# A change to a kernel

A Trainium2 kernel in Tile for eight cores. Each change is traced through the code before it is run; then its result is given, and at the end why.

## The inputs

From the reference program:

~~~python
kernel_name = 'mk_prb_d1_jaxref_r4_e9536c'
_drawn_inputs = setup_float32
def setup_float32(seed: int=0):
    np.random.seed(seed)
    _w = jnp.asarray
    def _L0_attn_setup():
        import jax, jax.numpy as jnp
        import numpy as np
        D_MODEL = 256
        N_HEADS = 16
        D_HEAD = D_MODEL // N_HEADS
        B, T = (2, 512)
        EPS = 1e-05
        key = jax.random.key(0)
        ks = jax.random.split(key, 5)
        s = 1.0 / np.sqrt(D_MODEL)
        return {'x': jax.random.normal(ks[0], (B, T, D_MODEL), dtype=jnp.float32), 'W_q': jax.random.normal(ks[1], (D_MODEL, D_MODEL), dtype=jnp.float32) * s, 'W_k': jax.random.normal(ks[2], (D_MODEL, D_MODEL), dtype=jnp.float32) * s, 'W_v': jax.random.normal(ks[3], (D_MODEL, D_MODEL), dtype=jnp.float32) * s, 'W_o': jax.random.normal(ks[4], (D_MODEL, D_MODEL), dtype=jnp.float32) * s, 'gn_weight': jnp.ones((D_MODEL,), dtype=jnp.float32), 'gn_bias': jnp.zeros((D_MODEL,), dtype=jnp.float32)}
    _L0_attn_in = _L0_attn_setup()
    def _L0_ffn_setup():
        import jax, jax.numpy as jnp
        import numpy as np
        D, H, O, E, TOPK = (256, 1024, 256, 8, 2)
        B, L = (2, 512)
        ROUTE_SCALE = 1.0
        key = jax.random.key(0)
        ks = jax.random.split(key, 7)
        gb = float(np.sqrt(6.0 / (E + D)))
        return {'x': jax.random.normal(ks[0], (B, L, D), dtype=jnp.float32), 'gate_w': jax.random.uniform(ks[1], (E, D), jnp.float32, -gb, gb), 'gate_b': jnp.zeros((E,), jnp.float32), 'w1': jax.random.normal(ks[2], (E, D, H), jnp.float32) * 0.02, 'b1': jnp.zeros((E, H), jnp.float32), 'w2': jax.random.normal(ks[3], (E, H, O), jnp.float32) * 0.02, 'b2': jnp.zeros((E, O), jnp.float32)}
    _L0_ffn_in = _L0_ffn_setup()
    _d = {'L0_attn_x': _L0_attn_in['x'], 'L0_attn_W_q': _L0_attn_in['W_q'], 'L0_attn_W_k': _L0_attn_in['W_k'], 'L0_attn_W_v': _L0_attn_in['W_v'], 'L0_attn_W_o': _L0_attn_in['W_o'], 'L0_attn_gn_weight': _L0_attn_in['gn_weight'], 'L0_attn_gn_bias': _L0_attn_in['gn_bias'], 'L0_ffn_gate_w': _L0_ffn_in['gate_w'], 'L0_ffn_gate_b': _L0_ffn_in['gate_b'], 'L0_ffn_w1': _L0_ffn_in['w1'], 'L0_ffn_b1': _L0_ffn_in['b1'], 'L0_ffn_w2': _L0_ffn_in['w2'], 'L0_ffn_b2': _L0_ffn_in['b2']}
    _x0 = _d['L0_attn_x']
    _d['L0_attn_x'] = jax.random.normal(jax.random.fold_in(jax.random.key(0), 1), (4, 1024, 256), dtype=_x0.dtype)
    del _x0
    return _d
def setup_float32(seed=0):
    import zlib
    import numpy as np
    out = dict(_drawn_inputs(seed))
    spreads = {'L0_attn_gn_weight': (1.0, 0.2),
     'L0_attn_gn_bias': (0.0, 0.1),
     'L0_ffn_gate_b': (0.0, 0.721),
     'L0_ffn_b1': (0.0, 0.474),
     'L0_ffn_b2': (0.0, 0.1)}
    factors = {}
    for name, (base, spread) in spreads.items():
        noise = np.random.default_rng([zlib.crc32(name.encode()), seed]).standard_normal(out[name].shape)
        drawn = base * np.exp(spread * noise) if base else spread * noise
        out[name] = jnp.asarray(drawn.astype(out[name].dtype))
    for name, factor in factors.items():
        out[name] = (out[name] * factor).astype(out[name].dtype)
    return out
def setup_inputs():
    return {k: jnp.asarray(v).astype(jnp.bfloat16) for k, v in setup_float32(0).items()}
~~~

## The kernel

This version passes the check below.

~~~python
import math
from contextlib import ExitStack
import ml_dtypes
import numpy as np
from concourse import bass, mybir
from concourse.libnrt import PhysicalAddress, logical_to_physical_core_id, get_dma_mask_from_physical
BF = mybir.dt.bfloat16
F32 = mybir.dt.float32
OP = mybir.AluOpType
ACTF = mybir.ActivationFunctionType
ET = mybir.EngineType
EPS = 1e-5
NE, H = 8, 1024
def input_shard_spec():
    return {"L0_attn_x": (("core_a", "core_b"), "hbm", None)}
def _tables():
    h = np.arange(16)
    lng = np.log(1.0 - 2.0 ** (-5.0 - h.astype(np.float64)))
    p = np.arange(128)
    f = {}
    hp = np.stack([p // 16, 8 + p // 16], 1)
    f["lng"] = lng[hp]
    f["nlng"] = -lng[hp]
    tok = (np.arange(4)[None, :] * 128 + p[:, None]).astype(np.float64)
    f["dktok"] = np.exp(-tok[:, :, None] * lng[None, None, :]).reshape(128, 64)
    f["par"] = np.stack([(p // 16) % 2 == 0, (p // 16) % 2 == 1], 1).astype(np.float64)
    bd = (p[:, None] // 16 == p[None, :] // 16).astype(np.float64)
    f["bd"] = bd
    f["sid"] = (np.arange(8)[None, :] * 128 + p[:, None]).astype(np.float64)
    f["bd32"] = bd / 32.0
    f["bdg"] = np.concatenate([bd * np.exp(512 * lng[hp[:, g]])[:, None] for g in range(2)], 1)
    off, cols, n = {}, [], 0
    for k, v in f.items():
        off[k] = (n, n + v.shape[1])
        n += v.shape[1]
        cols.append(v)
    fp = np.concatenate(cols, 1).astype(np.float32)
    b = {}
    b["ident"] = np.eye(128)
    b["caus"] = (p[:, None] <= p[None, :]).astype(np.float64)
    b["tri"] = (p[:, None] < p[None, :]).astype(np.float64)
    b["tokp"] = 2 * np.stack([np.stack([np.full(128, 128.0 * t), p], 1) for t in range(4)], 1).reshape(128, 8)
    boff, bcols, n = {}, [], 0
    for k, v in b.items():
        boff[k] = (n, n + v.shape[1])
        n += v.shape[1]
        bcols.append(v)
    return fp, off, np.concatenate(bcols, 1).astype(ml_dtypes.bfloat16), boff
def kernel(tc, ins, outs):
    nc = tc.nc
    ctx = ExitStack()
    with ctx:
        _body(ctx, tc, nc, ins, outs[0])
def _peer(arm, r):
    k = logical_to_physical_core_id(arm.logical - arm.logical % 8 + r, arm.node_id_4)
    pa = PhysicalAddress.from_phys(k, node_id=arm.node_id_4)
    return pa, get_dma_mask_from_physical(arm.pa.phys, pa.phys)
def _body(ctx, tc, nc, ins, out):
    fp, fo, bp, bo = _tables()
    cp = ctx.enter_context(tc.sbuf_pool(name="const", bufs=1))
    wk = ctx.enter_context(tc.sbuf_pool(name="work", bufs=3))
    ps = ctx.enter_context(tc.psum_pool(name="ps", bufs=1))
    F16 = mybir.dt.float16
    def bank(name, tag, shape=(128, 512), dt=F32):
        return ps.tile(list(shape), dt, name=name, tag=tag, bufs=2 if tag == "b" else 1)
    sin = cp.tile([128, 2, 128], BF, name="sin")
    ssend = cp.tile([128, 2, 128], BF, name="ssend")
    zsend = cp.tile([128, 2, 128], BF, name="zsend")
    stin = cp.tile([128, 4], F32, name="stin")
    st = cp.tile([128, 4], F32, name="st")
    gat = cp.tile([128, 4, 8, 256], BF, name="gat")
    ot = cp.tile([128, 4, 256], BF, name="ot")
    cc = ctx.enter_context(tc.collective(
        replica_groups=[list(range(8))], sems=6, shared_outs=[sin[:], stin[:], gat[:]]))
    ctx.enter_context(tc.manual_schedule(engines={ET.PE, ET.Activation, ET.DVE, ET.Pool, ET.SP}))
    fdr = nc.inline_tensor(fp, name="ftab")
    bdr = nc.inline_tensor(bp, name="btab")
    xs = cp.tile([128, 4, 256], BF, name="xs")
    xd = ins["L0_attn_x"][0].rearrange("(t p) d -> p t d", p=128)
    for i in range(2):
        nc.sync.dma_start(out=xs[:, 2 * i:2 * i + 2], in_=xd[:, 2 * i:2 * i + 2])
    cb = cp.tile([128, bp.shape[1]], BF, name="cb")
    nc.scalar.dma_start(out=cb[:], in_=bdr[:, :])
    vg = cp.tile([16, 128], BF, name="vg")
    nc.scalar.dma_start(out=vg[:], in_=ins["L0_ffn_gate_w"][:, :].rearrange("e (c p) -> (e c) p", p=128))
    wn = cp.tile([128, 4, 2, 256], BF, name="wn")
    gb = cp.tile([128, 8], BF, name="gb")
    cf = cp.tile([128, fp.shape[1]], F32, name="cf")
    def loadw(en, i):
        k = "L0_attn_W_" + "qkvo"[i]
        en.dma_start(out=wn[:, i], in_=ins[k][:, :].rearrange("(m p) d -> p m d", p=128))
    loadw(nc.sync, 1)
    loadw(nc.sync, 2)
    nc.scalar.dma_start(out=gb[:], in_=ins["L0_ffn_gate_b"][:].unsqueeze(0).to_broadcast([128, 8]))
    nc.scalar.preload_act_table_set("natural_log_exp_and_others")
    loadw(nc.scalar, 3)
    loadw(nc.sync, 0)
    nc.sync.dma_start(out=cf[:], in_=fdr[:, :])
    B = lambda k: cb[:, bo[k][0]:bo[k][1]]
    F = lambda k: cf[:, fo[k][0]:fo[k][1]]
    ident = B("ident")
    vn = cp.tile([128, 128], BF, name="vn")
    nc.vector.memzero(vn[:])
    it = cp.tile([128, 512], F32, name="it")
    dq = cp.tile([128, 2, 512], F32, name="dq")
    dk = cp.tile([128, 2, 512], F32, name="dk")
    iota8 = cp.tile([128, 8], F32, name="iota8")
    io2 = cp.tile([128, 1024], F16, name="io2")
    for k, r0, nr in [("L0_ffn_b1", 0, 64), ("L0_ffn_b2", 64, 16)]:
        nc.gpsimd.dma_start(out=vn[r0:r0 + nr, :], in_=ins[k][:, :].rearrange("e (c p) -> (e c) p", p=128))
    for k, r0 in [("L0_attn_gn_weight", 96), ("L0_attn_gn_bias", 98)]:
        nc.gpsimd.dma_start(out=vn[r0:r0 + 2, :], in_=ins[k][:].rearrange("(c p) -> c p", p=128))
    nc.gpsimd.iota(it[:], pattern=[[1, 512]], base=0, channel_multiplier=0, allow_small_or_imprecise_dtypes=True)
    nc.gpsimd.iota(iota8[:], pattern=[[1, 8]], base=0, channel_multiplier=0, allow_small_or_imprecise_dtypes=True)
    nc.gpsimd.iota(io2[:], pattern=[[2, 1024]], base=0, channel_multiplier=0, allow_small_or_imprecise_dtypes=True)
    w1 = cp.tile([128, NE, 2, H], BF, name="w1")
    w2 = cp.tile([128, NE, 8, 256], BF, name="w2")
    def loade(es):
        for e in es:
            nc.sync.dma_start(out=w1[:, e], in_=ins["L0_ffn_w1"][e].rearrange("(k p) h -> p k h", p=128))
            nc.sync.dma_start(out=w2[:, e], in_=ins["L0_ffn_w2"][e].rearrange("(c p) o -> p c o", p=128))
    loade(range(4))
    ones = cp.tile([128, 128], BF, name="ones")
    nc.vector.memset(ones[:], 1.0)
    eps = cp.tile([128, 1], F32, name="eps")
    nc.vector.memset(eps[:], EPS)
    M = cp.tile([128, 6, 8], BF, name="M")
    nc.vector.memzero(M[:])
    ge = cp.tile([128, 8, 9], F32, name="ge")
    nc.vector.memzero(ge[:])
    vp = cp.tile([128, 4, 8, 3, 16], BF, name="vp")
    nc.gpsimd.memzero(vp[:])
    nc.gpsimd.memzero(zsend[:])
    xg = cp.tile([128, 2, 1536], BF, name="xg")
    nc.gpsimd.memzero(xg[:, :, 1024:1536])
    yg = cp.tile([128, 2, 1536], BF, name="yg")
    nc.gpsimd.memzero(yg[:, :, 0:512])
    yes = []
    for i in range(2):
        yes.append(cp.tile([128, 2, 512], BF, name="ye%d" % i))
        nc.gpsimd.memzero(yes[i][:])
    wz = cp.tile([128, 512], BF, name="wz")
    nc.vector.memzero(wz[:])
    def warm(n, tag="y"):
        pw = bank("warm", tag)
        for _ in range(n):
            nc.tensor.matmul(pw[:], lhsT=wz[:, 0:128], rhs=wz[:], start=True, stop=True, skip_group_check=True)
    warm(6)
    bs = cp.tile([128, 4, 6], F32, name="bs")
    mv = cp.tile([128, 4, 2], F32, name="mv")
    rstd = cp.tile([128, 4], F32, name="rstd")
    xn = cp.tile([128, 4, 256], BF, name="xn")
    xT = cp.tile([128, 2, 512], BF, name="xT")
    xnT = cp.tile([128, 2, 512], BF, name="xnT")
    wT = cp.tile([128, 4, 2, 256], BF, name="wT")
    A_, V_ = nc.scalar.copy, nc.vector.tensor_copy
    def turn(src, dst, i, cpy):
        pt = bank("ptx", "b", (128, 2, 256), BF)
        for k in range(2):
            for t in range(2):
                nc.tensor.transpose(pt[:, k, t * 128:(t + 1) * 128], src[:, 2 * i + t, k * 128:(k + 1) * 128], ident)
        cpy(out=dst[:, :, i * 256:(i + 1) * 256], in_=pt[:])
    def turnw(i, tag):
        pt = bank("pt", tag, (128, 2, 256), BF)
        for m in range(2):
            for k in range(2):
                nc.tensor.transpose(pt[:, k, m * 128:(m + 1) * 128], wn[:, i, m, k * 128:(k + 1) * 128], ident)
        A_(out=wT[:, i], in_=pt[:])
    for t in range(4):
        nc.vector.bn_stats(out=bs[:, t], in_=xs[:, t])
    for t in range(4):
        nc.vector.bn_aggr(out=mv[:, t], in_=bs[:, t])
    pvg = bank("pvg", "s0", (128, 16), BF)
    turn(xs, xT, 0, A_)
    nc.tensor.transpose(pvg[:], vg[:], ident[0:16, 0:16])
    gwT = cp.tile([128, 8, 2], BF, name="gwT")
    A_(out=gwT[:], in_=pvg[:].rearrange("p (e k) -> p e k", k=2))
    turn(xs, xT, 1, V_)
    nc.scalar.activation(out=rstd[:], in_=mv[:, :, 1], func=ACTF.Ln, bias=eps[:])
    nc.scalar.activation(out=rstd[:], in_=rstd[:], func=ACTF.Exp, scale=-0.5)
    gw = gwT[:].rearrange("p e k -> p k e")
    pl = bank("pl", "y", (128, 5, 8))
    for k in range(2):
        nc.tensor.matmul(pl[:, 4], lhsT=ones[:], rhs=gw[:, k], start=k == 0, stop=k == 1)
    for t in range(4):
        for k in range(2):
            nc.tensor.matmul(pl[:, t], lhsT=xT[:, k, t * 128:(t + 1) * 128], rhs=gw[:, k], start=k == 0, stop=k == 1)
    def norm(t):
        nc.vector.tensor_scalar(out=xn[:, t], in0=xs[:, t], scalar1=mv[:, t, 0:1], scalar2=rstd[:, t:t + 1],
                                op0=OP.subtract, op1=OP.mult)
    def decay(g):
        nc.scalar.activation(out=dq[:, g], in_=it[:], func=ACTF.Exp, scale=F("lng")[:, g:g + 1])
        nc.scalar.activation(out=dk[:, g], in_=it[:], func=ACTF.Exp, scale=F("nlng")[:, g:g + 1])
    norm(0)
    decay(0)
    turnw(0, "s0")
    turnw(1, "s1")
    lg = cp.tile([128, 4, 8], F32, name="lg")
    lm = cp.tile([128, 4, 8], F32, name="lm")
    G = cp.tile([128, 8], F32, name="G")
    bc = lambda ap: ap.unsqueeze(2).to_broadcast([128, 4, 8])
    V_(out=G[:], in_=pl[:, 4])
    nc.vector.tensor_mul(out=lm[:], in0=G[:].unsqueeze(1).to_broadcast([128, 4, 8]), in1=bc(mv[:, :, 0]))
    norm(1)
    nc.vector.tensor_sub(out=lg[:], in0=pl[:, 0:4], in1=lm[:])
    turn(xn, xnT, 0, A_)
    norm(2)
    nc.vector.tensor_mul(out=lg[:], in0=lg[:], in1=bc(rstd[:]))
    norm(3)
    turn(xn, xnT, 1, A_)
    turnw(2, "s2")
    nc.vector.tensor_add(out=lg[:], in0=lg[:], in1=gb[:].unsqueeze(1).to_broadcast([128, 4, 8]))
    m8 = cp.tile([128, 4, 8], F32, name="m8")
    i8 = cp.tile([128, 4, 8], mybir.dt.uint16, name="i8")
    for t in range(4):
        nc.vector.max(out=m8[:, t], in_=lg[:, t])
    for t in range(4):
        nc.vector.max_index(out=i8[:, t], in_max=m8[:, t], in_values=lg[:, t])
    i8f = cp.tile([128, 8], F32, name="i8f")
    nc.vector.tensor_tensor(out=i8f[:, 0:8:2], in0=i8[:, :, 0], in1=i8[:, :, 1], op=OP.min)
    nc.vector.tensor_tensor(out=i8f[:, 1:8:2], in0=i8[:, :, 0], in1=i8[:, :, 1], op=OP.max)
    oh = cp.tile([128, 8, 8], F32, name="oh")
    gt = cp.tile([128, 8, 8], F32, name="gt")
    io_b = iota8[:].unsqueeze(1).to_broadcast([128, 8, 8])
    i8_b = i8f[:].unsqueeze(2).to_broadcast([128, 8, 8])
    nc.vector.tensor_tensor(out=oh[:], in0=io_b, in1=i8_b, op=OP.is_equal)
    Mp = cp.tile([128, 4, 8], BF, name="Mp")
    nc.vector.tensor_add(out=M[:, 1:5], in0=oh[:, 0:8:2], in1=oh[:, 1:8:2])
    nc.vector.tensor_tensor(out=gt[:], in0=io_b, in1=i8_b, op=OP.is_gt)
    nc.vector.tensor_add(out=Mp[:], in0=gt[:, 0:8:2], in1=gt[:, 1:8:2])
    ex = cp.tile([128, 4, 8], F32, name="ex")
    sm = cp.tile([128, 4], F32, name="sm")
    rt = cp.tile([128, 4, 10], BF, name="rt")
    tid = cp.tile([128, 8], F32, name="tid")
    prs = cp.tile([128, 8, 10], F32, name="prs")
    gm = cp.tile([128, 8, 8], F32, name="gm")
    gs = cp.tile([128, 8], F32, name="gs")
    PT = cp.tile([128, 8, 512], BF, name="PT")
    def gates():
        nc.vector.tensor_sub(out=ex[:], in0=lg[:], in1=bc(m8[:, :, 0]))
        nc.scalar.activation(out=ex[:], in_=ex[:], func=ACTF.Exp)
        nc.vector.reduce_sum(out=sm[:], in_=ex[:], axis=mybir.AxisListType.X)
        nc.vector.reciprocal(out=sm[:], in_=sm[:])
        V_(out=rt[:, :, 0:2], in_=B("tokp").rearrange("p (t s) -> p t s", s=2))
        nc.vector.tensor_mul(out=rt[:, :, 2:10], in0=ex[:], in1=bc(sm[:]))
        nc.vector.tensor_tensor(out=ge[:, :, 0:8], in0=F("sid").unsqueeze(2).to_broadcast([128, 8, 8]),
                                in1=pps[:, 0].unsqueeze(1).to_broadcast([128, 8, 8]), op=OP.is_ge)
    def slots():
        pr = bank("pr", "b", (128, 8, 10))
        for b in range(8):
            for t in range(4):
                nc.tensor.matmul(pr[:, b], lhsT=P[:, t, b * 128:(b + 1) * 128], rhs=rt[:, t], start=t == 0, stop=t == 3,
                                 skip_group_check=True)
        V_(out=prs[:], in_=pr[:])
        nc.vector.tensor_add(out=tid[:], in0=prs[:, :, 0], in1=prs[:, :, 1])
        nc.vector.tensor_sub(out=gm[:], in0=ge[:, :, 0:8], in1=ge[:, :, 1:9])
        nc.vector.tensor_mul(out=gm[:], in0=gm[:], in1=prs[:, :, 2:10])
        nc.vector.reduce_sum(out=gs[:], in_=gm[:], axis=mybir.AxisListType.X)
    def ptab(b):
        nc.vector.tensor_scalar(out=PT[:, b], in0=io2[:, 0:512], scalar1=tid[:, b:b + 1], scalar2=gs[:, b:b + 1],
                                op0=OP.is_equal, op1=OP.mult)
    qd = cp.tile([128, 2, 512], BF, name="qd")
    qp = cp.tile([128, 2, 4, 2, 128], BF, name="qp")
    kd = cp.tile([128, 2, 512], BF, name="kd")
    kt = cp.tile([128, 4, 256], BF, name="kt")
    pqk = {}
    def proj(i, g, tag):
        pq = pqk[i, g] = bank("pqk", tag)
        for k in range(2):
            nc.tensor.matmul(pq[:], lhsT=wT[:, i, k, g * 128:(g + 1) * 128], rhs=xnT[:, k], start=k == 0, stop=k == 1)
    def qout(g):
        nc.vector.scalar_tensor_tensor(out=qd[:, g], in0=pqk[0, g][:], scalar=0.25, in1=dq[:, g], op0=OP.mult, op1=OP.mult)
    def qpar(g):
        for par in range(2):
            nc.vector.tensor_scalar(
                out=qp[:, g, :, par], in0=qd[:, g].rearrange("p (c i) -> p c i", c=4),
                scalar1=F("par")[:, par:par + 1], scalar2=None, op0=OP.mult)
    def kout(g):
        nc.vector.tensor_mul(out=kd[:, g], in0=pqk[1, g][:], in1=dk[:, g])
    pkvs = {}
    kr = cp.tile([128, 4, 256], BF, name="kr")
    def kvproj(t, tag):
        pkv = bank("pkv", tag, (128, 2, 256))
        for k in range(2):
            nc.tensor.matmul(pkv[:], lhsT=xnT[:, k, t * 128:(t + 1) * 128], rhs=wT[:, 1:3, k, :], start=k == 0, stop=k == 1)
        A_(out=vp[:, t, :, 0:3:2, :], in_=pkv[:, 1].rearrange("p (r q d) -> p r q d", q=2, d=16))
        A_(out=kr[:, t], in_=pkv[:, 0])
        nc.gpsimd.tensor_mul(out=kt[:, t].rearrange("p (h d) -> p h d", h=16),
                             in0=kr[:, t].rearrange("p (h d) -> p h d", h=16),
                             in1=F("dktok")[:, t * 16:(t + 1) * 16].unsqueeze(2).to_broadcast([128, 16, 16]))
    proj(0, 0, "b")
    proj(1, 0, "b")
    proj(0, 1, "d")
    pp = bank("pp", "s3", (128, 6, 8))
    nc.tensor.matmul(pp[:], lhsT=B("tri"), rhs=M[:], start=True, stop=False, skip_group_check=True)
    for t in range(4):
        nc.tensor.matmul(pp[:, t + 2:6], lhsT=ones[:], rhs=M[:, t + 1:t + 2].to_broadcast([128, 4 - t, 8]),
                         start=False, stop=False, skip_group_check=True)
    for t in range(4):
        nc.tensor.matmul(pp[:, 0:5], lhsT=ones[:], rhs=Mp[:, t:t + 1].to_broadcast([128, 5, 8]),
                         start=False, stop=t == 3, skip_group_check=True)
    proj(1, 1, "y")
    for t in range(4):
        kvproj(t, "s%d" % (t % 3))
    pv = bank("pv", "s1", (128, 128), BF)
    nc.tensor.transpose(pv[:], vn[:], ident)
    vT = cp.tile([128, 128], F32, name="vT")
    pps = cp.tile([128, 6, 8], F32, name="pps")
    V_(out=pps[:], in_=pp[:])
    sl = cp.tile([128, 8], F32, name="sl")
    sd = cp.tile([128, 2, 4], F32, name="sd")
    slm = cp.tile([128, 4, 2, 8], F32, name="slm")
    nc.vector.tensor_mul(out=slm[:], in0=oh[:].rearrange("p (t s) e -> p t s e", s=2),
                         in1=pps[:, 1:5].unsqueeze(2).to_broadcast([128, 4, 2, 8]))
    nc.vector.reduce_sum(out=sl[:], in_=slm[:].rearrange("p t s e -> p (t s) e"), axis=mybir.AxisListType.X)
    nc.vector.scalar_tensor_tensor(out=sd[:, 0], in0=sl[:, 0:8:2], scalar=-1.0, in1=sl[:, 1:8:2], op0=OP.mult, op1=OP.subtract)
    nc.vector.tensor_sub(out=sd[:, 1], in0=sl[:, 1:8:2], in1=sl[:, 0:8:2])
    pgs = [bank("pg%d" % i, "s%d" % i) for i in range(4)]
    P = cp.tile([128, 4, 1024], BF, name="P")
    yT = cp.tile([128, 2, 512], BF, name="yT")
    P2 = yT[:].rearrange("p a b -> p (a b)")
    ad = wk.tile([128, 3, 1024], F16, name="ad", tag="hT", bufs=2)
    regs = cp.tile([1, 2, 8], mybir.dt.int32, name="regs")
    for t in range(3):
        if t == 1:
            A_(out=vT[:], in_=pv[:])
        nc.scalar.activation(out=ad[:, t], in_=io2[:], func=ACTF.Abs, bias=sd[:, 0, t:t + 1])
    for h in range(2):
        hs_ = slice(h * 512, h * 512 + 512)
        nc.vector.tensor_scalar(out=P[:, 3, hs_], in0=io2[:, hs_], scalar1=0.5, scalar2=sl[:, 6:7], op0=OP.mult, op1=OP.is_equal)
        nc.vector.tensor_scalar(out=P2[:, hs_], in0=io2[:, hs_], scalar1=0.5, scalar2=sl[:, 7:8], op0=OP.mult, op1=OP.is_equal)
        nc.vector.tensor_scalar(out=regs[:, h], in0=pps[0:1, 5 * h], scalar1=float(h), scalar2=1024.0 - 512 * h,
                                op0=OP.max, op1=OP.min)
        nc.vector.tensor_add(out=P[:, 3, hs_], in0=P[:, 3, hs_], in1=P2[:, hs_])
    clamp = "the vector engine clamps the loaded offsets to 0..1024 and counts to 1..512"
    srs = {}
    def counts(et, en):
        ns = nc.values_load_multi_w_load_instructions(regs[0:1, 1], engines=(et,), min_val=1, max_val=512,
                                                      skip_runtime_bounds_check_because=clamp)[1]
        srs[et] = [en.shape_register(e) for e in range(8)]
        for e in range(0, 8, 4):
            en.move_shape(srs[et][e:e + 4], [[(1, n)] for n in ns[e:e + 4]])
    def firsts(et, e0):
        return nc.values_load_multi_w_load_instructions(regs[0:1, 0, e0:8], engines=(et,), min_val=0, max_val=1024,
                                                        skip_runtime_bounds_check_because=clamp)[1]
    counts(ET.PE, nc.tensor)
    offs = [0] + list(firsts(ET.Pool, 1))
    for n_, t in enumerate((3, 0, 1, 2)):
        if t < 3:
            nc.vector.tensor_scalar(out=P[:, t], in0=ad[:, t], scalar1=sd[:, 1, t:t + 1], scalar2=None, op0=OP.is_equal)
        for i in range(4):
            nc.tensor.matmul(pgs[i][:], lhsT=xn[:, t, i % 2 * 128:(i % 2 + 1) * 128],
                             rhs=P[:, t, i // 2 * 512:(i // 2 + 1) * 512], start=n_ == 0, stop=n_ == 3)
    decay(1)
    counts(ET.Activation, nc.scalar)
    counts(ET.DVE, nc.vector)
    off7 = firsts(ET.DVE, 7)
    for g in range(2):
        qout(g)
        kout(g)
        qpar(g)
    for i in range(4):
        A_(out=xg[:, i % 2, i // 2 * 512:(i // 2 + 1) * 512], in_=pgs[i][:])
    S = cp.tile([128, 3, 2, 128], BF, name="S")
    def state(c):
        pu = bank("pu", "s%d" % ((c + 1) % 4), (128, 2, 128))
        for g in range(2):
            for j in range(c + 1):
                nc.tensor.matmul(pu[:, g], lhsT=kt[:, j, g * 128:(g + 1) * 128],
                                 rhs=vp[:, j, 4 * g:4 * g + 4, 0:3:2, :], start=j == 0, stop=j == c)
        if c < 3:
            nc.vector.tensor_mul(out=S[:, c], in0=pu[:], in1=F("bd").unsqueeze(1).to_broadcast([128, 2, 128]))
        else:
            nc.vector.tensor_mul(out=ssend[:], in0=pu[:], in1=F("bdg").rearrange("p (g n) -> p g n", g=2))
    hTs, xes = {}, {}
    def stage(e):
        if e:
            xes[e] = wk.tile([128, 2, 512], BF, name="xe", tag="xe", bufs=3)
            nc.gpsimd.tensor_copy(out=xes[e][:], in_=xg[:, :, bass.ds(offs[e], 512)])
        else:
            xes[e] = xg
    cyc = [0]
    def unit(e, c, tag="b", act=None):
        sr, xe = {k: v[e] for k, v in srs.items()}, xes[e]
        if e not in hTs:
            hTs[e] = wk.tile([128, 8, 512], BF, name="hT", tag="hT", bufs=2)
        hT = hTs[e]
        ph = bank("ph", tag)
        for k in range(2):
            nc.tensor.matmul(ph[:].shape_from_register(sr[ET.PE]), lhsT=w1[:, e, k, c * 128:(c + 1) * 128],
                             rhs=xe[:, k, 0:512].shape_from_register(sr[ET.PE]),
                             start=k == 0, stop=k == 1)
        bias = vT[:, e * 8 + c:e * 8 + c + 1]
        if (c % 2 == 0) if act is None else act:
            s_ = sr[ET.Activation]
            nc.scalar.activation(out=hT[:, c].shape_from_register(s_), in_=ph[:].shape_from_register(s_),
                                 func=ACTF.Relu, bias=bias)
        else:
            s_ = sr[ET.DVE]
            nc.vector.tensor_scalar(out=hT[:, c].shape_from_register(s_), in0=ph[:].shape_from_register(s_),
                                    scalar1=bias, scalar2=0.0, op0=OP.add, op1=OP.max)
    pyg = {}
    def down(e, m, cs, act=None):
        sr, hT = {k: v[e] for k, v in srs.items()}, hTs[e]
        if m not in pyg:
            pyg[m] = bank("pyg", "y" if e < 4 or m == 0 else "d")
        py_ = pyg[m]
        for c in cs:
            nc.tensor.matmul(py_[:].shape_from_register(sr[ET.PE]), lhsT=w2[:, e, c, m * 128:(m + 1) * 128],
                             rhs=hT[:, c].shape_from_register(sr[ET.PE]), start=c == 0, stop=c == 7)
        if 7 not in cs:
            return
        del pyg[m]
        bias = vT[:, 64 + e * 2 + m:65 + e * 2 + m]
        ye = yes[e % 2] if e else yg
        onact = m == 0 or act is True
        s_ = sr[ET.Activation if onact else ET.DVE]
        dst, src = ye[:, m, 0:512].shape_from_register(s_), py_[:].shape_from_register(s_)
        if onact:
            nc.scalar.activation(out=dst, in_=src, func=ACTF.Identity, bias=bias)
        else:
            nc.vector.tensor_scalar(out=dst, in0=src, scalar1=bias, scalar2=None, op0=OP.add)
        if m and e < 7:
            put(e)
        if e == 7:
            V_(out=yg[:, m, bass.ds(off7[0], 512)], in_=ye[:, m])
    ring = ("b", "b", "s0", "s1", "s2", "s3")
    def both(e, extra=(), act=None, tags=("b",)):
        extra = list(extra)
        for c in range(8):
            unit(e, c, tags[cyc[0] % len(tags)], act)
            cyc[0] += 1
            if extra:
                extra.pop(0)()
            down(e - 1, c // 4, range(c % 4 * 2, c % 4 * 2 + 2), act)
        for f in extra:
            f()
    def put(e):
        if e:
            nc.gpsimd.tensor_copy(out=yg[:, :, bass.ds(offs[e], 512)], in_=yes[e % 2][:])
    ysb = cp.tile([128, 2, 2], F32, name="ysb")
    ybs = cp.tile([128, 2, 6], F32, name="ybs")
    pys, As = {}, {}
    def score(g, h):
        tl = [bank("psc%d" % r, "s%d" % r, (128, 2, 2, 128)) for r in range(4)]
        for cc_ in range(2):
            c = 2 * h + cc_
            for r in range(4):
                nc.tensor.matmul(tl[r][:, cc_], lhsT=kd[32 * r:32 * r + 32, g, c * 128:(c + 1) * 128],
                                 rhs=qp[32 * r:32 * r + 32, g, c], start=True, stop=True)
        def out_(r):
            A = wk.tile([128, 2, 2, 128], BF, name="A", tag="A%d" % r, bufs=2)
            nc.vector.tensor_mul(out=A[:].rearrange("p a b c -> p (a b) c"), in0=tl[r][:].rearrange("p a b c -> p (a b) c"),
                                 in1=B("caus").unsqueeze(1).to_broadcast([128, 4, 128]))
            As[g, h, r] = A
        return [lambda r=r: out_(r) for r in range(4)]
    def begin(g):
        py = pys[g] = bank("py", "d")
        nc.tensor.matmul(py[:], lhsT=wz[:, 0:128], rhs=qd[:, g], start=True, stop=False, skip_group_check=True)
        for c in range(1, 4):
            nc.tensor.matmul(py[:, c * 128:(c + 1) * 128], lhsT=S[:, c - 1, g], rhs=qd[:, g, c * 128:(c + 1) * 128],
                             start=False, stop=False, skip_group_check=True)
    def attend(g, h):
        py = pys[g]
        for cc_ in range(2):
            c = 2 * h + cc_
            for par in range(2):
                for r in range(4):
                    nc.tensor.matmul(py[32 * r:32 * r + 32, c * 128:(c + 1) * 128],
                                     lhsT=vp[:, c, 4 * g + r].rearrange("p s d -> p (s d)")[:, par * 16:par * 16 + 32],
                                     rhs=As[g, h, r][:, cc_, par], start=False, stop=False, skip_group_check=True)
    def inter(g):
        py = pys[g]
        nc.tensor.matmul(py[:], lhsT=sin[:, g], rhs=qd[:, g], start=False, stop=True, skip_group_check=True)
        A_(out=yT[:, g], in_=py[:])
        nc.vector.bn_stats(out=ybs[:, g], in_=py[:])
        nc.vector.bn_aggr(out=ysb[:, g], in_=ybs[:, g])
        V_(out=st[:, 2 * g:2 * g + 1], in_=ysb[:, g, 0:1])
        nc.vector.scalar_tensor_tensor(out=st[:, 2 * g + 1:2 * g + 2], in0=ysb[:, g, 0:1], scalar=ysb[:, g, 0:1],
                                       in1=ysb[:, g, 1:2], op0=OP.mult, op1=OP.add)
    state(3)
    for arm in tc.SwitchCoreId([ET.Pool], n=128):
        me = arm.logical % 8
        pa, mask = _peer(arm, me ^ 1)
        cc.remote_dma(sin[:], (ssend if me % 2 == 0 else zsend)[:], remote_sem=cc.sems[0],
                      pid=pa.pnc, routing_id=pa.rid, dma_engine_mask=mask)
        cc.wait_inc(cc.sems[0], bin(mask).count("1"), acquire=[sin[:]])
    nc.gpsimd.memzero(w1[:, 4, 0, 0:2])
    loade(range(4, 8))
    stage(0)
    stage(1)
    state(0)
    unit(0, 0, act=True)
    state(1)
    unit(0, 1, act=True)
    state(2)
    unit(0, 2, act=True)
    begin(0)
    ev = score(0, 0)
    for f in ev:
        f()
    for c in range(3, 8):
        unit(0, c, act=True)
    stage(2)
    both(1, act=True)
    attend(0, 0)
    for f in score(0, 1):
        f()
    stage(3)
    both(2, act=True)
    attend(0, 1)
    inter(0)
    for f in score(1, 0):
        f()
    begin(1)
    stage(4)
    both(3, act=True)
    attend(1, 0)
    for f in score(1, 1):
        f()
    stage(5)
    both(4, act=True)
    attend(1, 1)
    inter(1)
    for arm in tc.SwitchCoreId([ET.Pool], n=128):
        me = arm.logical % 8
        pa, mask = _peer(arm, me ^ 1)
        cc.remote_dma(stin[:], st[:], remote_sem=cc.sems[1], pid=pa.pnc, routing_id=pa.rid, dma_engine_mask=mask)
        cc.wait_inc(cc.sems[1], bin(mask).count("1"), acquire=[stin[:]])
    stage(6)
    gates()
    slots()
    turnw(3, "s0")
    both(5, [lambda b=b: ptab(b) for b in range(4)], tags=ring)
    stage(7)
    st2 = cp.tile([128, 4], F32, name="st2")
    hs = cp.tile([128, 2, 2], F32, name="hs")
    a_ = cp.tile([128, 2], F32, name="a_")
    b_ = cp.tile([128, 2], F32, name="b_")
    yn = cp.tile([128, 2, 512], BF, name="yn")
    def heads():
        nc.vector.tensor_add(out=st2[:], in0=st[:], in1=stin[:])
        pst = bank("pst", ring[cyc[0] % 6], (128, 4))
        cyc[0] += 1
        nc.tensor.matmul(pst[:], lhsT=F("bd32"), rhs=st2[:], start=True, stop=True)
        V_(out=hs[:], in_=pst[:].rearrange("p (g s) -> p g s", g=2))
    def scales():
        nc.vector.tensor_mul(out=a_[:], in0=hs[:, :, 0], in1=hs[:, :, 0])
        nc.vector.tensor_sub(out=a_[:], in0=hs[:, :, 1], in1=a_[:])
        nc.scalar.activation(out=a_[:], in_=a_[:], func=ACTF.Ln, bias=eps[:])
        nc.scalar.activation(out=a_[:], in_=a_[:], func=ACTF.Exp, scale=-0.5)
    def shifts():
        nc.vector.tensor_mul(out=a_[:], in0=a_[:], in1=vT[:, 96:98])
        nc.vector.tensor_mul(out=b_[:], in0=hs[:, :, 0], in1=a_[:])
        nc.vector.tensor_sub(out=b_[:], in0=vT[:, 98:100], in1=b_[:])
    def normed(g):
        nc.vector.tensor_scalar(out=yn[:, g], in0=yT[:, g], scalar1=a_[:, g:g + 1], scalar2=b_[:, g:g + 1],
                                op0=OP.mult, op1=OP.add)
    both(6, [lambda b=b: ptab(b) for b in range(4, 8)] + [heads, scales], tags=ring)
    for c, f in zip(range(8), [shifts, lambda: normed(0), lambda: normed(1)] + [lambda: 0] * 5):
        unit(7, c, ring[cyc[0] % 6])
        cyc[0] += 1
        f()
        down(6, c // 4, range(c % 4 * 2, c % 4 * 2 + 2))
    pos = [bank("pfin%d" % t, "s%d" % t, (128, 256)) for t in range(4)]
    for t in range(4):
        for g in range(2):
            nc.tensor.matmul(pos[t][:], lhsT=yn[:, g, t * 128:(t + 1) * 128], rhs=wT[:, 3, g], start=g == 0, stop=False)
    for m in range(2):
        down(7, m, range(8))
    warm(4, "b")
    ys = cp.tile([128, 8, 256], BF, name="ys")
    for b in range(0, 8, 2):
        pt = bank("pty", "b", (128, 2, 256), BF)
        for j in range(2):
            for m in range(2):
                nc.tensor.transpose(pt[:, j, m * 128:(m + 1) * 128], yg[:, m, (b + j) * 128:(b + j + 1) * 128], ident)
        (A_ if b % 4 else V_)(out=ys[:, b:b + 2], in_=pt[:])
    for t in range(4):
        for b in range(8):
            nc.tensor.matmul(pos[t][:], lhsT=PT[:, b, t * 128:(t + 1) * 128], rhs=ys[:, b], start=False, stop=b == 7)
        nc.vector.tensor_add(out=ot[:, t], in0=pos[t][:], in1=xs[:, t])
    of = out[:, :, :].flatten_outer_dims().rearrange("(r t p) o -> p t r o", t=4, p=128)
    for arm in tc.SwitchCoreId([ET.Pool, ET.SP], n=128):
        me = arm.logical % 8
        if me:
            pa, mask = _peer(arm, 0)
            for t in range(4):
                cc.remote_dma(gat[:, t, me], ot[:, t], remote_sem=cc.sems[2 + t], pid=pa.pnc, routing_id=pa.rid,
                              dma_engine_mask=mask)
        else:
            for t in range(4):
                nc.sync.dma_start(out=of[:, t, 0], in_=ot[:, t])
                inc = 0
                for r in range(1, 8):
                    k = logical_to_physical_core_id(arm.logical + r, arm.node_id_4)
                    inc += bin(get_dma_mask_from_physical(k, arm.pa.phys)).count("1")
                cc.wait_inc(cc.sems[2 + t], inc, acquire=[gat[:, t]])
                nc.sync.dma_start(out=of[:, t, 1:8], in_=gat[:, t, 1:8])
~~~

## The check

Each version is built for the chip and then run in the instruction-level simulator with its race detector on. The run must end, and the outputs must be finite and agree with the reference within bounds. A version can fail by a data race, a semaphore race, a deadlock, NaN or inf, wrong values, a read of memory that it has not written, or a refusal by the build. The simulator fills memory that was never written with NaN and refuses most reads of bytes that still belong to an earlier tile. Tile gives a tile its slot at its first write; tiles of one tag take their slots in the order in which the code first writes them, while other ready work may be reordered; a deadlock over slots is found when the kernel is built.

## Change 1, to the kernel above

~~~diff
--- before.py
+++ after.py
@@ -192,7 +192,6 @@
         nc.scalar.activation(out=dq[:, g], in_=it[:], func=ACTF.Exp, scale=F("lng")[:, g:g + 1])
         nc.scalar.activation(out=dk[:, g], in_=it[:], func=ACTF.Exp, scale=F("nlng")[:, g:g + 1])
     norm(0)
-    decay(0)
     turnw(0, "s0")
     turnw(1, "s1")
     lg = cp.tile([128, 4, 8], F32, name="lg")
@@ -209,6 +208,7 @@
     norm(3)
     turn(xn, xnT, 1, A_)
     turnw(2, "s2")
+    decay(0)
     nc.vector.tensor_add(out=lg[:], in0=lg[:], in1=gb[:].unsqueeze(1).to_broadcast([128, 4, 8]))
     m8 = cp.tile([128, 4, 8], F32, name="m8")
     i8 = cp.tile([128, 4, 8], mybir.dt.uint16, name="i8")
@@ -290,7 +290,6 @@
                              in1=F("dktok")[:, t * 16:(t + 1) * 16].unsqueeze(2).to_broadcast([128, 16, 16]))
     proj(0, 0, "b")
     proj(1, 0, "b")
-    proj(0, 1, "d")
     pp = bank("pp", "s3", (128, 6, 8))
     nc.tensor.matmul(pp[:], lhsT=B("tri"), rhs=M[:], start=True, stop=False, skip_group_check=True)
     for t in range(4):
@@ -299,9 +298,10 @@
     for t in range(4):
         nc.tensor.matmul(pp[:, 0:5], lhsT=ones[:], rhs=Mp[:, t:t + 1].to_broadcast([128, 5, 8]),
                          start=False, stop=t == 3, skip_group_check=True)
+    for t in range(4):
+        kvproj(t, "s%d" % (t % 3))
+    proj(0, 1, "d")
     proj(1, 1, "y")
-    for t in range(4):
-        kvproj(t, "s%d" % (t % 3))
     pv = bank("pv", "s1", (128, 128), BF)
     nc.tensor.transpose(pv[:], vn[:], ident)
     vT = cp.tile([128, 128], F32, name="vT")
@@ -355,15 +355,14 @@
     counts(ET.Activation, nc.scalar)
     counts(ET.DVE, nc.vector)
     off7 = firsts(ET.DVE, 7)
-    for g in range(2):
-        qout(g)
-        kout(g)
-        qpar(g)
+    qout(0)
+    kout(0)
+    qpar(0)
     for i in range(4):
         A_(out=xg[:, i % 2, i // 2 * 512:(i // 2 + 1) * 512], in_=pgs[i][:])
     S = cp.tile([128, 3, 2, 128], BF, name="S")
     def state(c):
-        pu = bank("pu", "s%d" % ((c + 1) % 4), (128, 2, 128))
+        pu = bank("pu", "bdyb"[c], (128, 2, 128))
         for g in range(2):
             for j in range(c + 1):
                 nc.tensor.matmul(pu[:, g], lhsT=kt[:, j, g * 128:(g + 1) * 128],
@@ -425,16 +424,6 @@
         if e == 7:
             V_(out=yg[:, m, bass.ds(off7[0], 512)], in_=ye[:, m])
     ring = ("b", "b", "s0", "s1", "s2", "s3")
-    def both(e, extra=(), act=None, tags=("b",)):
-        extra = list(extra)
-        for c in range(8):
-            unit(e, c, tags[cyc[0] % len(tags)], act)
-            cyc[0] += 1
-            if extra:
-                extra.pop(0)()
-            down(e - 1, c // 4, range(c % 4 * 2, c % 4 * 2 + 2), act)
-        for f in extra:
-            f()
     def put(e):
         if e:
             nc.gpsimd.tensor_copy(out=yg[:, :, bass.ds(offs[e], 512)], in_=yes[e % 2][:])
@@ -473,7 +462,8 @@
         py = pys[g]
         nc.tensor.matmul(py[:], lhsT=sin[:, g], rhs=qd[:, g], start=False, stop=True, skip_group_check=True)
         A_(out=yT[:, g], in_=py[:])
-        nc.vector.bn_stats(out=ybs[:, g], in_=py[:])
+    def stats(g):
+        nc.vector.bn_stats(out=ybs[:, g], in_=yT[:, g])
         nc.vector.bn_aggr(out=ysb[:, g], in_=ybs[:, g])
         V_(out=st[:, 2 * g:2 * g + 1], in_=ysb[:, g, 0:1])
         nc.vector.scalar_tensor_tensor(out=st[:, 2 * g + 1:2 * g + 2], in0=ysb[:, g, 0:1], scalar=ysb[:, g, 0:1],
@@ -487,52 +477,21 @@
         cc.wait_inc(cc.sems[0], bin(mask).count("1"), acquire=[sin[:]])
     nc.gpsimd.memzero(w1[:, 4, 0, 0:2])
     loade(range(4, 8))
-    stage(0)
-    stage(1)
-    state(0)
-    unit(0, 0, act=True)
-    state(1)
-    unit(0, 1, act=True)
-    state(2)
-    unit(0, 2, act=True)
-    begin(0)
-    ev = score(0, 0)
-    for f in ev:
-        f()
-    for c in range(3, 8):
-        unit(0, c, act=True)
-    stage(2)
-    both(1, act=True)
-    attend(0, 0)
-    for f in score(0, 1):
-        f()
-    stage(3)
-    both(2, act=True)
-    attend(0, 1)
-    inter(0)
-    for f in score(1, 0):
-        f()
-    begin(1)
-    stage(4)
-    both(3, act=True)
-    attend(1, 0)
-    for f in score(1, 1):
-        f()
-    stage(5)
-    both(4, act=True)
-    attend(1, 1)
-    inter(1)
-    for arm in tc.SwitchCoreId([ET.Pool], n=128):
-        me = arm.logical % 8
-        pa, mask = _peer(arm, me ^ 1)
-        cc.remote_dma(stin[:], st[:], remote_sem=cc.sems[1], pid=pa.pnc, routing_id=pa.rid, dma_engine_mask=mask)
-        cc.wait_inc(cc.sems[1], bin(mask).count("1"), acquire=[stin[:]])
-    stage(6)
-    gates()
-    slots()
-    turnw(3, "s0")
-    both(5, [lambda b=b: ptab(b) for b in range(4)], tags=ring)
-    stage(7)
+    ring = ("b", "b", "s0", "s1", "s2", "s3")
+    def slot(i, act=None, tag="b"):
+        e, c = i // 8, i % 8
+        if c == 5 and e < 7:
+            stage(e + 1)
+        if e < 8:
+            unit(e, c, tag, act)
+        if e:
+            down(e - 1, c // 4, range(c % 4 * 2, c % 4 * 2 + 2), act)
+    def swap():
+        for arm in tc.SwitchCoreId([ET.Pool], n=128):
+            me = arm.logical % 8
+            pa, mask = _peer(arm, me ^ 1)
+            cc.remote_dma(stin[:], st[:], remote_sem=cc.sems[1], pid=pa.pnc, routing_id=pa.rid, dma_engine_mask=mask)
+            cc.wait_inc(cc.sems[1], bin(mask).count("1"), acquire=[stin[:]])
     st2 = cp.tile([128, 4], F32, name="st2")
     hs = cp.tile([128, 2, 2], F32, name="hs")
     a_ = cp.tile([128, 2], F32, name="a_")
@@ -556,12 +515,61 @@
     def normed(g):
         nc.vector.tensor_scalar(out=yn[:, g], in0=yT[:, g], scalar1=a_[:, g:g + 1], scalar2=b_[:, g:g + 1],
                                 op0=OP.mult, op1=OP.add)
-    both(6, [lambda b=b: ptab(b) for b in range(4, 8)] + [heads, scales], tags=ring)
-    for c, f in zip(range(8), [shifts, lambda: normed(0), lambda: normed(1)] + [lambda: 0] * 5):
-        unit(7, c, ring[cyc[0] % 6])
-        cyc[0] += 1
+    stage(0)
+    state(0)
+    qout(1)
+    kout(1)
+    state(1)
+    state(2)
+    nxt = [0]
+    def run(n, act=None, tags=("b",)):
+        for _ in range(n):
+            i = nxt[0]
+            a = act if act is None or isinstance(act, bool) else act[i % len(act)]
+            slot(i, a, tags[i % len(tags)])
+            nxt[0] += 1
+    run(2, True)
+    begin(0)
+    for f in score(0, 0):
         f()
-        down(6, c // 4, range(c % 4 * 2, c % 4 * 2 + 2))
+    qpar(1)
+    run(7, True)
+    attend(0, 0)
+    for f in score(0, 1):
+        f()
+    run(6, True)
+    run(1, False)
+    attend(0, 1)
+    inter(0)
+    for f in score(1, 0):
+        f()
+    begin(1)
+    run(6, True)
+    stats(0)
+    run(1, False)
+    attend(1, 0)
+    for f in score(1, 1):
+        f()
+    run(6, True)
+    run(1, False)
+    attend(1, 1)
+    inter(1)
+    stats(1)
+    run(1, True)
+    swap()
+    third = (True, False, True, True, False, True, True, False)
+    gates()
+    run(4, True)
+    slots()
+    turnw(3, "s0")
+    work = [lambda b=b: ptab(b) for b in range(8)]
+    for _ in range(8):
+        run(1, third, ring)
+        work.pop(0)()
+    for f in (heads, scales, shifts, lambda: normed(0), lambda: normed(1)):
+        run(1, third, ring)
+        f()
+    run(64 - nxt[0], third, ring)
     pos = [bank("pfin%d" % t, "s%d" % t, (128, 256)) for t in range(4)]
     for t in range(4):
         for g in range(2):
~~~

### Trace

1. The hunks, in order.
 - `decay(0)` moves from after `norm(0)` to after `turnw(2, "s2")`. It touches `dq[:,0]`, `dk[:,0]` and the ScalarE queue.
 - `proj(0,1,"d")` and `proj(1,1,"y")` now follow the four `kvproj`. Tags are d, y, s0 to s2.
 - Only `qout(0)`, `kout(0)`, `qpar(0)` remain before the xg copies. Group 1 moves later.
 - `state(c)` takes its bank from `"bdyb"[c]` instead of s tags.
 - `both` is deleted. `inter` loses its statistics, and new `stats(g)` reads `yT` instead of `py`.
 - The main sequence becomes `slot(i)` and `run(n)`, with `stage(e+1)` at c=5 and `swap()` wrapping the second exchange (`sems[1]`).
 - The places of ptab, heads, scales, shifts and normed among the units and downs change. No tile is added.

2. Is `dq[:,0]` ready before its reader? `decay(0)` writes `dq[:, g]` and `dk[:, g]` from `it` and `cf`. `qout(0)` and `kout(0)` come much later in the code, after `decay(1)`. Tile derives the cross-engine wait from that write, so the move only shifts ScalarE work.

3. Early banks. The passing tag map has eight banks: b twice, then d, y and s0 to s3. `proj(0,0)` and `proj(1,0)` take both b slots. `pp` takes s3, and `kvproj` 0..3 take s0, s1, s2, s0. The fourth needs both ScalarE copies of the first `pkv`; these are traced before it, and they wait for PE work already issued. `proj(0,1)` then takes d, which is unused so far. `proj(1,1)` takes y after `pl`, whose last reader is the subtract into `lg`, earlier on VectorE. `pv` takes s1 after `pkv(1)` is copied. `pgs` take s0 to s3 after `pkv`, `pv` and `pp` are read by lines that precede them. No circular wait is found here.

4. Do the `state` banks wait on a later line? `state(3)` uses b: `qout(0)` and `kout(0)` already read both b tiles. `state(0)` uses the other b slot. Next come `qout(1)` and `kout(1)`, which free d and y. Then `state(1)` takes d and `state(2)` takes y. Had `qout(1)` come after `state(1)`, d would have locked; the printed order is `state(0)`, `qout(1)`, `kout(1)`, `state(1)`, `state(2)`. `dq[:,1]` and `dk[:,1]` were written by `decay(1)`. The slots therefore free in order.

5. Accumulation inside `pu`. For each g the j loop runs to its stop before the other g starts. The Trainium skill's PSUM page says a first matmul clears the bits of the whole bank on the quadrants written, not the data. Group 0 is already complete when g=1 starts, so its sums survive.

6. Count of `run`.
 - run(2) gives i=0,1; run(7) gives 2..8; 6+1 give 9..15; 6+1 give 16..22; 6+1 give 23..29; run(1) gives 30.
 - After `swap` and `gates`, run(4) gives 31..34. The eight ptab trips give 35..42, and the five function trips give 43..47.
 - `64 - nxt[0]` is 16, giving 48..63.

 At i=63, e=7, c=7, so `down(6,1,range(6,8))` closes expert 6. The retained `down(7, m, range(8))` does the last expert. Every unit and every down occurs once, in rising expert order.

7. Bank d over that run. `begin(0)` takes d after `state(1)`'s `pu` is read into S. `inter(0)` follows i=15 and reads `py` through ScalarE, then `begin(1)` takes d. `inter(1)` follows i=29. The first `pyg` on d needs e≥4 and m=1, which is `down(4,1,...)` at i=44. That lies after `inter(1)`. Bank y: `state(2)` is read before the first down at i=8; afterwards m=0 finishes at c=3 and m=1 opens at c=4. Each closes before the next opens.

8. Banks s. `score(0,0)` follows the copies of `pgs` into `xg`. Each later score follows the VectorE multiplies of the previous one. `turnw(3,"s0")` follows `score(1,1)`. Ring units start at i=35, 35%6=5, so s3; the first s0 is i=38, after `turnw`'s copy. `pst` uses `ring[cyc[0] % 6]`; `cyc` now stays 0, giving b, a legal tag. `pfin` comes after all units. None is held by a later line.

9. Work tags. `hT` has two slots. `ad` takes the first and `hT` 0 the second; `hT` 1 at i=8 waits for the `P` lines reading `ad`. `hT` 2 at i=16 waits for `down(0,1,range(6,8))` at i=15. `xe` has three: `stage(1)` at i=5, `stage(2)` at 13, `stage(3)` at 21. `stage(4)` at 29 needs `unit(1,7)` at i=15. `A%d` with two slots: `score(1,0)` needs `attend(0,0)`, which is traced earlier, and `score(1,1)` needs `attend(0,1)`. All earlier.

10. Are group 1 operands written before use? `score(1,0)` reads `kd[:,1]` and `qp[:,1]`. `kout(1)` precedes the run and `qpar(1)` follows `score(0,0)`. `begin(1)` reads `qd[:,1]` from `qout(1)` and S[:, :, 1] from the states. `begin(0)` reads S after `state(2)`. All sources exist.

11. `stats(g)`: `bn_stats` reads `yT[:, g]`, 512 bf16 values in SBUF, legal for VectorE as the same call on `xs` is a bf16 SBUF read. `yT` also serves as `P2`, but those reads end in the P loop, and `inter(g)` rewrites all 512 columns before `stats(g)`. The statistics now come from rounded values; rounding noise averages over 512 tokens, so mean and second moment move very little, and `normed` uses the same rounded `yT`.

12. Can the Pool queue hang in `swap`? Its wait needs the peer's `st`, made by `stats(0)` (after i=21) and `stats(1)` after `inter(1)`. These need PE work up to i=29, whose `xe` 3 was staged at i=21 and whose first exchange is earlier. `stage(4)` at i=29 is ahead of the wait, and `put(2)` at i=31 is behind it but nothing before `swap` needs it. `sems[1]` is still incremented and awaited once per core, and `stin` has no earlier reader.

13. Does shifting units to VectorE break operands? `third` and `run(1,False)` select the VectorE branch with `srs[ET.DVE][e]`, loaded for all eight experts by `counts(ET.DVE, ...)` beforehand. At i=15, `down(0,1,...)` with False lets VectorE write `yg`; `put(1)` on Pool later overlaps it, and tile dependencies order these. `yes` is zeroed, so stale columns stay finite; each later put covers the tail of the one before. Later on, `ptab` reads `tid` and `gs` after `slots`, and `heads` runs after `swap`.

14. Weighing. No lock, unwritten read or operand fault follows from the lines. The riskiest new access is `state(1)` and `state(2)` taking d and y, which hold group 1 projections; `qout(1)` and `kout(1)` just before release them. The remaining doubt is scheduling detail and the rounded statistics. The forecast is a pass.

Verdict before the run: it passes the check (chance of passing: 90 in 100).

### Result

The version passed the check.

## Why change 1 passed

A near version deadlocked:

~~~text
concourse.bass_interp.DeadlockException: Deadlock detected!
Tile pu_783 (needed by I-784, InstMatmult from kernel.py::368) is waiting for a slot of tag 'y' of pool 'ps' (bufs=1); all of that tag's slots are held by pqk_348.
If the tiles on a line above must be live at the same time, raise bufs= for their tag or give some of them another tag.
Core 0, ins I-785, InstMatmult from kernel.py::368 deadlocked waiting for instruction I-784, InstMatmult from kernel.py::368 to start in instruction I-785
Core 0, ins I-786, InstTensorTensor from kernel.py::371 deadlocked waiting for instruction I-785, InstMatmult from kernel.py::368 to complete in instruction I-786
[cut]
~~~

From that version to this one:

~~~diff
--- before.py
+++ after.py
@@ -363,5 +363,5 @@
     S = cp.tile([128, 3, 2, 128], BF, name="S")
     def state(c):
-        pu = bank("pu", "ydbb"[c], (128, 2, 128))
+        pu = bank("pu", "bdyb"[c], (128, 2, 128))
         for g in range(2):
             for j in range(c + 1):
~~~

The weakest place is the bank that each `state(c)` takes while group 1's projections are still unread. Tags d and y have one slot each: `proj(0, 1, "d")` fills d and `proj(1, 1, "y")` fills y. `qout(1)` releases d and `kout(1)` releases y.

The passing string `"bdyb"[c]` gives `state(3)` and `state(0)` tag b, whose two projection tiles `qout(0)` and `kout(0)` have already read. Then come `qout(1)` and `kout(1)`, and only after them `state(1)` on d and `state(2)` on y.

The near version differs only in `"ydbb"[c]`, so `state(0)`, which stands before `kout(1)`, asks for y. The message says `pu_783` waits for a slot of tag `y` held by `pqk_348`; that tile is `pqk[1, 1]`, the only `pqk` tile that the code puts on y. The state multiply writing `S` (I-786, blocked through I-785) is, by the code, ahead of `kout(1)` on VectorE, so the release stands behind its own waiter.

The deciding rule is that a tile gets its slot at its first write, and that a slot never comes free when the work that releases it stands behind its own waiter in one engine's order, as `kout(1)` stands behind the multiply on VectorE. The one-slot count comes from the code and the message. The near version's build gives no program, so nothing of it reaches a chip.

The trace in hindsight. The forecast was right, and step 4 decided it: `state(0)` on b, then `qout(1)` and `kout(1)`, then d and y.

Step 8 is false in "`cyc` now stays 0": `heads` runs `cyc[0] += 1` once. The value is 0 when `pst` picks its tag, so b is right, and afterwards it is 1.

Step 12 is false in "`put(2)` at i=31 is behind it", said of the wait: the `wait_inc` here holds no engine. Later users of `stin`, here `heads`, wait for the count. The Pool queue is held by the `remote_dma` needing this core's `st`.

The counts in step 6 recount correctly to 64. The pass settles the doubts about scheduling and rounded statistics for this check.

To carry over. When PSUM tags are reassigned in a manually scheduled kernel, find for each one-slot tag the last reader of the tile holding it and check that this reader stands before the new tile's first write.
